# A change to a kernel

A Trainium2 kernel in raw Bass. Each change is traced through the code before it is run; then its result is given, and at the end why.

## The inputs

From the reference program:

~~~python
kernel_name = 'mk_dlrm_tower_d1_rec_r8_bd6c0c'
~~~

The reference program's inputs, by name, type and shape:

~~~text
dense_ctx: float32 [2048, 16]
ids: int32 [2048, 40]
tbl_0: float32 [1250, 32]
tbl_1: float32 [125000, 32]
tbl_2: float32 [125000, 32]
tbl_3: float32 [1000, 32]
tbl_4: float32 [1250, 32]
tbl_5: float32 [12500, 32]
tbl_6: float32 [12500, 32]
tbl_7: float32 [12500, 32]
tbl_8: float32 [1250, 32]
tbl_9: float32 [1250, 32]
tbl_10: float32 [12500, 32]
tbl_11: float32 [125000, 32]
tbl_12: float32 [1250, 32]
tbl_13: float32 [1000, 32]
tbl_14: float32 [1250, 32]
tbl_15: float32 [1250, 32]
tbl_16: float32 [125000, 32]
tbl_17: float32 [1000, 32]
tbl_18: float32 [1250, 32]
tbl_19: float32 [12500, 32]
tbl_20: float32 [12500, 32]
tbl_21: float32 [1000, 32]
tbl_22: float32 [12500, 32]
tbl_23: float32 [12500, 32]
tbl_24: float32 [1000, 32]
tbl_25: float32 [1250, 32]
tbl_26: float32 [1000, 32]
tbl_27: float32 [12500, 32]
tbl_28: float32 [12500, 32]
tbl_29: float32 [1250, 32]
tbl_30: float32 [12500, 32]
tbl_31: float32 [1000, 32]
tbl_32: float32 [125000, 32]
tbl_33: float32 [1250, 32]
tbl_34: float32 [1000, 32]
tbl_35: float32 [1000, 32]
tbl_36: float32 [1250, 32]
tbl_37: float32 [1250, 32]
tbl_38: float32 [1250, 32]
tbl_39: float32 [1000, 32]
W_top1: float32 [796, 512]
b_top1: float32 [512]
W_top2: float32 [512, 256]
b_top2: float32 [256]
W_top3: float32 [256, 1]
L0_rec_W: float32 [780, 32, 32]
~~~

## The kernel

This version passes the check below. Lines that stand in the diff are not repeated here, as marked.

~~~python
from contextlib import ExitStack
import numpy as np
import concourse.bass as bass
from concourse import mybir
B, F, D = 2048, 40, 32
P = 128
NB = 256
G = B // NB
T = NB // P
FC = P // D
C = F // FC
PARTS = 4
NCTX = 16
N1, N2 = 512, 256
M1, M2 = N1 // P, N2 // P
UNITS = [(ci, cj) for cj in range(C) for ci in range(cj + 1)]
NU = len(UNITS)
START = [c * (c + 1) // 2 for c in range(C + 1)]
UPB = 8
NZ = (NU + 1 + UPB - 1) // UPB
SLOTS = 5
SPLITS = 5
TILES = 2 * C + FC * (NU - C)
# ... lines 24 to 33 stand in the diff
    full = u - cj
    return 2 * cj + q if ci == cj else 2 * C + FC * full + q
def split_of(u):
    return tile_of(u, 0) // (FC * SU)
def fields_of(u, q, s):
    ci, cj = UNITS[u]
    if ci == cj:
        return FC * cj + (s + 1 + q) % FC, FC * cj + s
    return FC * ci + q, FC * cj + s
# ... lines 43 to 56 stand in the diff
        def ps(name, shape, dt):
# ... lines 58 to 75 stand in the diff
        ctx_t = sb("ctx_t", [P, NB], F32)
        w1_s = sb("w1_s", [P, NZ, N1], F32)
        w2_s = sb("w2_s", [P, M1, N2], F32)
        w3_s = sb("w3_s", [P, M2], F32)
        b1_s = sb("b1_s", [P, M1], F32)
        b2_s = sb("b2_s", [P, M2], F32)
        h1 = sb("h1", [P, M1, NB], F32)
        h2 = sb("h2", [P, M2, NB], F32)
        y_s = sb("y_s", [1, NB], F32)
# ... lines 85 to 93 stand in the diff
        gathered = [sem(f"gathered{s}") for s in range(SLOTS)]
# ... lines 95 to 107 stand in the diff
        y_ready = sem("y_ready")
        multiplied = sem("multiplied")
        reduced = sem("reduced")
        ctx_added = sem("ctx_added")
        z_copied = sem("z_copied")
        ctx_loaded = sem("ctx_loaded")
# ... lines 114 to 120 stand in the diff
                pool.wait_ge(ids_ready[c], g * 16 + 16)
                if not first or c >= SLOTS:
                    pool.wait_ge(transposed, g * C + (c - SLOTS + 1))
                pool.sem_inc(chunk_begun, 1)
                for t in range(T):
                    for f in range(FC):
                        k = t * FC + f
                        pool.indirect_dma_start(
                            out=rows[:, slot, t, f * D:(f + 1) * D], out_offset=None,
                            in_=tables[FC * c + f],
                            in_offset=bass.IndirectOffsetOnAxis(ap=idx[:, c, k:k + 1], axis=0),
                        ).then_inc(gathered[slot], 16)
        def gathered_value(g, c):
            per = 16 * T * FC
            return g * (per * C // SLOTS) + per * (c // SLOTS + 1)
        @block.gpsimd
        def _(pool):
            gather_group(pool, 0, True)
            with pool.Fori(1, G) as g:
                gather_group(pool, g, False)
        @block.sync
# ... lines 142 to 155 stand in the diff
                sp.wait_ge(gathered[c % SLOTS], gathered_value(g, c))
                sp.dma_start(idx[:, c, :], ids[:, bass.ds(g + 1, 1), c, :].rearrange("p a k -> p (a k)")).then_inc(ids_ready[c], 16)
            def load_ctx(g):
                sp.dma_start(ctx_t[0:NCTX, :], ctx[:, bass.ds(g * NB, NB)]).then_inc(ctx_loaded, 16)
# ... lines 160 to 178 stand in the diff
            sp.dma_start(w3_s[:, :], w3).then_inc(mlp_weights, 16)
            sp.dma_start(b1_s[:, :], b1).then_inc(mlp_weights, 16)
            sp.dma_start(b2_s[:, :], b2).then_inc(mlp_weights, 16)
            for c in range(C // 2, C):
                reload_ids(0, c)
            with sp.Fori(1, G - 1) as g:
                sp.wait_ge(ctx_added, g)
                load_ctx(g)
                for c in range(C // 2):
                    reload_ids(g, c)
                store_y(g - 1, bank_x_uses(g) + Y_USES)
                for c in range(C // 2, C):
                    reload_ids(g, c)
# ... lines 192 to 222 stand in the diff
            if ci == 0:
                v.wait_ge(stack_ready, g * C + (cj + 1))
            v.wait_ge(y_ready, g * NU + (p + 1))
            if p >= 2:
                v.wait_ge(reduced, g * NU + (p - 1))
            elif p == 0 and not first:
                v.wait_ge(reduced, g * NU)
            nc.vector.tensor_tensor(
# ... lines 231 to 278 stand in the diff
                a.wait_ge(multiplied, g * NU + START[c - SLOTS + 1])
            elif not young:
                a.wait_ge(multiplied, g * NU - NU + START[c + C - SLOTS + 1])
            nc.scalar.activation(x_chunk[:, c % SLOTS, :], p_x[:, 0:NB], ACT.Copy).then_inc(bank_x_read, 1)
            if not young:
# ... lines 284 to 295 stand in the diff
                nc.scalar.activation(h1[:, i, :], p_x[:, 0:NB], ACT.Relu,
                                     bias=b1_s[:, i:i + 1]).then_inc(bank_x_read, 1)
            elif i < M1 + M2:
                m = i - M1
                nc.scalar.activation(h2[:, m, :], p_x[:, 0:NB], ACT.Relu,
                                     bias=b2_s[:, m:m + 1]).then_inc(bank_x_read, 1)
            else:
# ... lines 303 to 340 stand in the diff
            scalar_group(a, G - 1, last=True)
            for i in range(PIECES):
                piece_out(a, G - 1, i, False)
        def transpose_chunk(t, n, c, bank_uses, young):
            t.wait_ge(x_low, n + 1)
            if not (young and c == 0):
# ... lines 347 to 359 stand in the diff
                t.wait_ge(stack_ready, g * C + (cj + 1))
            if first and (p == 0 or split_of(p) > max(split_of(u) for u in range(p))):
                t.wait_ge(s_placed[split_of(p)], N_PLACED)
            if p >= 2:
                t.wait_ge(multiplied, g * NU + (p - 1))
            elif p == 0 and not first:
                t.wait_ge(multiplied, g * NU)
            for q in range(n_tiles(p)):
# ... lines 368 to 383 stand in the diff
            if m == 0 and k >= 2:
                t.wait_ge(z_copied, g * NZ + (k - 1))
            elif p == 0 and not first:
                t.wait_ge(z_copied, g * NZ)
            t.wait_ge(multiplied, g * NU + (p + 1))
            for q in range(n_tiles(p)):
                begin = not any(n_tiles(u) > q for u in range(UPB * k, p))
                end = k < NZ - 1 and not any(n_tiles(u) > q for u in range(p + 1, UPB * (k + 1)))
                last = nc.tensor.matmul(p_z[D * q:D * q + D, k % 2, 0:NB], sel_s[:, m, :],
                                        prod[:, p % 2, q, :], start=begin, stop=end)
            last.then_inc(reduced, 1)
        def add_ctx(t, g):
            t.wait_ge(ctx_loaded, g * 16 + 16)
            for q in range(FC):
                last = nc.tensor.matmul(p_z[D * q:D * q + D, (NZ - 1) % 2, 0:NB], selc_s[:, q, :], ctx_t[:, :],
                                        start=False, stop=True)
            last.then_inc(ctx_added, 1)
        def dense_piece(t, g, i, bank_uses):
            if i == 0:
                t.wait_ge(z_copied, g * NZ + NZ)
            t.wait_ge(bank_x_read, bank_uses)
            if i < M1:
                for k in range(NZ):
                    last = nc.tensor.matmul(p_x[:, 0:NB], w1_s[:, k, i * P:(i + 1) * P], z[:, k, :],
                                            start=k == 0, stop=k == NZ - 1)
            elif i < M1 + M2:
                m = i - M1
                for k in range(M1):
                    last = nc.tensor.matmul(p_x[:, 0:NB], w2_s[:, k, m * P:(m + 1) * P], h1[:, k, :],
                                            start=k == 0, stop=k == M1 - 1)
            else:
                for k in range(M2):
                    last = nc.tensor.matmul(p_x[0:1, 0:NB], w3_s[:, k:k + 1], h2[:, k, :],
                                            start=k == 0, stop=k == M2 - 1)
            last.then_inc(piece_done, 1)
# ... lines 419 to 430 stand in the diff
                interact(t, g, p, first)
            reduce(t, g, NU - 2, first)
            reduce(t, g, NU - 1, first)
            add_ctx(t, g)
# ... lines 435 to 446 stand in the diff
            t.wait_ge(mlp_weights, 16 * 5)
            with t.Fori(1, G - 1) as g:
                tensor_group(t, g)
            uses = tensor_group(t, G - 1, last=True)
            for i in range(PIECES):
                dense_piece(t, G - 1, i, uses + i)
def _layouts():
    pair_of = {}
    for i in range(F):
        for j in range(i + 1, F):
            pair_of[i, j] = pair_of[j, i] = len(pair_of) // 2
    tile_pairs = np.zeros((TILES, FC), np.int64)
    z_pair = np.full(NZ * P, -1, np.int64)
    seen = set()
    for u in range(NU):
        for q in range(n_tiles(u)):
            for s in range(FC):
                pair = pair_of[fields_of(u, q, s)]
                tile_pairs[tile_of(u, q), s] = pair
                if pair not in seen:
                    seen.add(pair)
                    z_pair[(u // UPB) * P + D * q + FC * (u % UPB) + s] = pair
    for r in range(NCTX):
        z_pair[(NU // UPB) * P + D * (r // FC) + FC * (NU % UPB) + r % FC] = F * (F - 1) // 2 + r
    sel = np.zeros((P, UPB, D), np.float32)
    for s in range(FC):
        for m in range(UPB):
            sel[D * s:D * s + D, m, FC * m + s] = 1
# ... lines 475 to 485 stand in the diff
    w = w.reshape(CU, FC, FC, D, D)
    w1 = np.zeros((NZ * P, N1), np.float32)
    w1[z_pair >= 0] = a["W_top1"][z_pair[z_pair >= 0]]
    arrays = {
        "ids_in": ids,
        "ctx_in": a["dense_ctx"].T,
        "w_in": w.transpose(1, 3, 0, 2, 4).reshape(P, CU, P),
        "wt_in": w.transpose(1, 4, 0, 2, 3).reshape(P, CU, P),
        "w1_in": w1.reshape(NZ, P, N1).transpose(1, 0, 2),
        "b1_in": a["b_top1"].reshape(M1, P).T,
        "w2_in": a["W_top2"].reshape(M1, P, N2).transpose(1, 0, 2),
        "b2_in": a["b_top2"].reshape(M2, P).T,
# ... lines 498 to 503 stand in the diff
    arrays = {k: np.ascontiguousarray(v) for k, v in {**arrays, **tables}.items()}
    nc = bacc.Bacc("TRN2", target_bir_lowering=False, num_devices=1)
    aps = {k: nc.dram_tensor(k, v.shape, mybir.dt.from_np(v.dtype), kind="ExternalInput").ap()
# ... lines 507 to 513 stand in the diff
~~~

## The check

Each version is built for the chip and then run in the instruction-level simulator with its race detector on. The run must end, and the outputs must be finite and agree with the reference within bounds. A version can fail by a data race, a semaphore race, a deadlock, NaN or inf, wrong values, a read of memory that it has not written, or a refusal by the build. The simulator fills memory that was never written with NaN and refuses most reads of bytes that still belong to an earlier tile. The race detector takes semaphore waits and drains, with what follows from them, as order. Queue order serves between TensorE's matmuls and transposes, except in the row-tile case below; on another engine it does not order a compute instruction's write after an earlier compute instruction's read, whatever the distance. It also counts as data races, when nothing orders them, two engines on one PSUM bank and 32-partition quadrant, reads included; two matmuls from different row tiles of one tiling mode into one bank and quadrant; and two Pool instructions in which different Q7 cores both read or both write the same 16 partitions, the cores being counted from each operand's start partition. A wait on an engine's compute instruction covers its earlier compute instructions. Most reads of SBUF or PSUM bytes last written under another tensor's name are refused, padding included.

## Change 1, to the kernel above

~~~diff
--- before.py
+++ after.py
@@ -24,10 +24,18 @@
 CU = TILES // FC
 SU = CU // SPLITS
 PIECES = M1 + M2 + 1
-F32, BF16, I32, U32 = mybir.dt.float32, mybir.dt.bfloat16, mybir.dt.int32, mybir.dt.uint32
+NS = 16
+EXPONENT = 0x7F800000
+TINY = 2.0 ** -60
+X_EXP, S_EXP = 13, 12
+F32, F16, BF16 = mybir.dt.float32, mybir.dt.float16, mybir.dt.bfloat16
+I32, U32 = mybir.dt.int32, mybir.dt.uint32
+AX = mybir.AxisListType
 ALU, ACT = mybir.AluOpType, mybir.ActivationFunctionType
-LEAD_H, LEAD_R, LEAD_L, LEAD_T = 6, 5, 4, 3
-PIECE_AT = {1: 0, 2: 1, 4: 2, 5: 3, 6: 4, 8: 5, 9: 6}
+LEAD_S, LEAD_L, LEAD_T = 6, 4, 3
+PIECE_AT = {1: 0, 2: 1, 4: 2, 5: 3, 9: 4, 10: 5, 11: 6}
+TURN_AT = {UPB * k + 6: k for k in range(NZ - 1)} | {49: NZ - 1}
+UNDO_AT = {UPB * k + 8 - (k > 0): k for k in range(NZ - 1)} | {50: NZ - 1}
 SPLIT_AT = {-6: 0, -5: 1, 1: 2, 7: 3, 18: 4}
 def tile_of(u, q):
     ci, cj = UNITS[u]
@@ -43,14 +51,24 @@
 def n_tiles(u):
     return 2 if UNITS[u][0] == UNITS[u][1] else FC
 EARLY = sum(START[c] < LEAD_T for c in range(C))
-Y_USES = PIECES + sum(0 <= START[c] - LEAD_T <= max(PIECE_AT) for c in range(C))
-def bank_x_uses(g):
-    return g * (C + PIECES) + (EARLY - PIECES)
 def chunks_at(p, lead):
     own = [(c, False) for c in range(C) if START[c] - lead == p]
     nxt = [(c, True) for c in range(C) if START[c] - lead + NU == p]
     return own + nxt
-def build(nc, ids, ctx, w, wt, w1, b1, w2, b2, w3, sel, selc, eyef, tables, out):
+def bank_x_steps(p, first=False, last=False):
+    steps = [("chunk", c, nxt) for c, nxt in chunks_at(p, LEAD_T) if not (nxt and last)]
+    steps += [("turn", TURN_AT[p], False)] if p in TURN_AT else []
+    steps += [("undo", UNDO_AT[p], False)] if p in UNDO_AT else []
+    steps += [("dense", PIECE_AT[p], False)] if p in PIECE_AT and not first else []
+    return steps
+USES = sum(len(bank_x_steps(p)) for p in range(NU))
+Y_USES = sum(len(bank_x_steps(p)) for p in range(max(PIECE_AT) + 1))
+def bank_x_uses(g):
+    return g * USES + (EARLY - PIECES)
+def undo_use(k, first, last):
+    steps = [step for p in range(NU) for step in bank_x_steps(p, first, last)]
+    return steps.index(("undo", k, False)) + 1
+def build(nc, ids, ctx, w, wt, w1, b1, w2, b2, w3, sel, selc, sel_undo, undo_rows, eyef, tables, out):
     with ExitStack() as stack:
         def sb(name, shape, dt):
             return stack.enter_context(nc.sbuf_tensor(name, shape, dt))
@@ -58,18 +76,30 @@
             return stack.enter_context(nc.psum_tensor(name, shape, dt))
         def sem(name):
             return stack.enter_context(nc.semaphore(name))
-        s_first = sb("s_first", [P, TILES, P], BF16)
-        s_second = sb("s_second", [P, TILES, P], BF16)
-        w_sum = sb("w_sum", [P, SU, P], F32)
-        w_swapped = sb("w_swapped", [P, SU, P], F32)
-        s_h = sb("s_h", [P, 2, SU, P], BF16)
-        s_m = sb("s_m", [P, 2, SU, P], BF16)
-        s_l = sb("s_l", [P, 2, SU, P], BF16)
+        s_parts = sb("s_parts", [P, TILES, P], F16)
+        w_sum = sb("w_sum", [P, CU, P], F32)
+        w_swapped = sb("w_swapped", [P, CU, P], F32)
+        s_h = sb("s_h", [P, 2, SU, P], F16)
+        s_l = sb("s_l", [P, 2, SU, P], F16)
+        w_max = sb("w_max", [P, SPLITS + 1], F32)
+        w_max_all = sb("w_max_all", [1, 3], F32)
+        ones = sb("ones", [1, P], F32)
+        s_power = sb("s_power", [P, 1], F32)
+        s_scale = sb("s_scale", [P, 1], F32)
+        undo_rows_s = sb("undo_rows_s", [NS, 2], F32)
+        undo_scale = sb("undo_scale", [NS, 1], F32)
+        sel_undo_f = sb("sel_undo_f", [NS, NZ, P], F32)
+        sel_undo_s = sb("sel_undo_s", [NS, NZ, P], BF16)
+        x_max = sb("x_max", [P, 2, T], F32)
+        x_clamped = sb("x_clamped", [P, 2, T], F32)
+        x_power = sb("x_power", [P, T, NS], F32)
+        x_scale = sb("x_scale", [P, 2, T], F32)
+        powers_t = sb("powers_t", [NS, NB], BF16)
+        undo = sb("undo", [P, 2, NB], F32)
         idx = sb("idx", [P, C, T * FC], I32)
         rows = sb("rows", [P, SLOTS, T, P], F32)
-        parts = sb("parts", [P, 2, T * FC, PARTS, D], BF16)
-        rest = sb("rest", [P, 2, T * FC, D], F32)
-        x_stack = sb("x_stack", [P, F, NB], BF16)
+        parts = sb("parts", [P, 2, T, FC, 2, D], F16)
+        x_stack = sb("x_stack", [P, F, NB], F16)
         x_chunk = sb("x_chunk", [P, SLOTS, NB], F32)
         prod = sb("prod", [P, 2, FC, NB], F32)
         z = sb("z", [P, NZ, NB], F32)
@@ -85,9 +115,9 @@
         sel_s = sb("sel_s", [P, UPB, D], F32)
         selc_s = sb("selc_s", [P, FC, D], F32)
         eye_f = sb("eye_f", [P, P], F32)
-        eye_b = sb("eye_b", [P, P], BF16)
+        eye_h = sb("eye_h", [P, P], F16)
         p_y = ps("p_y", [P, 2, FC, NB], F32)
-        p_stack = ps("p_stack", [P, FC, NB], BF16)
+        p_stack = ps("p_stack", [P, FC, NB], F16)
         p_x = ps("p_x", [P, 512], F32)
         p_z = ps("p_z", [P, 2, 512], F32)
         ids_ready = [sem(f"ids_ready{c}") for c in range(C)]
@@ -95,13 +125,18 @@
         chunk_begun = sem("chunk_begun")
         consts = sem("consts")
         mlp_weights = sem("mlp_weights")
-        w_loaded = sem("w_loaded")
-        s_summed, s_high, s_rest, s_mid, s_parts = (sem(n) for n in
-                                                    ("s_summed", "s_high", "s_rest", "s_mid", "s_parts"))
+        w_loaded = [sem(f"w_loaded{k}") for k in range(SPLITS)]
+        wt_loaded = [sem(f"wt_loaded{k}") for k in range(SPLITS)]
+        w_maxed, w_turned, w_power_known, s_power_out, s_scaled = (
+            sem(n) for n in ("w_maxed", "w_turned", "w_power_known", "s_power_out", "s_scaled"))
+        s_summed, s_high, s_low = (sem(n) for n in ("s_summed", "s_high", "s_low"))
+        vector_step = sem("vector_step")
         s_placed = [sem(f"s_placed{k}") for k in range(SPLITS)]
         zeroed = sem("zeroed")
         eye_cast = sem("eye_cast")
-        x_high, x_rest, x_mid, x_low = (sem(n) for n in ("x_high", "x_rest", "x_mid", "x_low"))
+        x_maxed, x_scaled, x_high, x_low = (sem(n) for n in ("x_maxed", "x_scaled", "x_high", "x_low"))
+        x_clamp, x_powered = sem("x_clamp"), sem("x_powered")
+        turned, undo_made, undo_cast = (sem(n) for n in ("turned", "undo_made", "undo_cast"))
         transposed = sem("transposed")
         stack_ready = sem("stack_ready")
         bank_x_read = sem("bank_x_read")
@@ -114,7 +149,7 @@
         piece_done = sem("piece_done")
         y_stored = sem("y_stored")
         block = stack.enter_context(nc.Block())
-        N_PLACED = 16 * 6 * FC
+        N_PLACED = 16 * PARTS * FC
         def gather_group(pool, g, first):
             for c in range(C):
                 slot = c % SLOTS
@@ -142,14 +177,10 @@
         def _(sp):
             for c in range(C):
                 sp.dma_start(idx[:, c, :], ids[:, 0, c, :]).then_inc(ids_ready[c], 16)
-            def load_w(k):
-                sp.dma_start(w_sum[:, :, :], w[:, k * SU:(k + 1) * SU, :]).then_inc(w_loaded, 16)
-                sp.dma_start(w_swapped[:, :, :], wt[:, k * SU:(k + 1) * SU, :]).then_inc(w_loaded, 16)
             def place(k):
                 for q in range(FC):
-                    for dst, row, src in ((s_first, 0, s_h), (s_first, 1, s_h), (s_first, 2, s_h),
-                                          (s_first, 3, s_m), (s_second, 0, s_l), (s_second, 1, s_m)):
-                        tiles = dst[D * row:D * row + D, FC * SU * k:FC * SU * (k + 1), :]
+                    for row, src in enumerate((s_h, s_h, s_l, s_l)):
+                        tiles = s_parts[D * row:D * row + D, FC * SU * k:FC * SU * (k + 1), :]
                         sp.dma_start(tiles.rearrange("p (u q) n -> p u q n", q=FC)[:, :, q, :],
                                      src[D * q:D * q + D, k % 2, :, :]).then_inc(s_placed[k], 16)
             def reload_ids(g, c):
@@ -160,19 +191,24 @@
             def store_y(g, uses):
                 sp.wait_ge(bank_x_read, uses)
                 sp.dma_start(out[:, bass.ds(g * NB, NB)], y_s[:, :]).then_inc(y_stored, 16)
-            load_w(0)
+            for k in range(SPLITS):
+                sp.dma_start(w_sum[:, k * SU:(k + 1) * SU, :],
+                             w[:, k * SU:(k + 1) * SU, :]).then_inc(w_loaded[k], 16)
             sp.dma_start(eye_f[:, :], eyef).then_inc(consts, 16)
             sp.dma_start(sel_s[:, :, :], sel).then_inc(consts, 16)
             sp.dma_start(selc_s[:, :, :], selc).then_inc(consts, 16)
+            sp.dma_start(sel_undo_f[:, :, :], sel_undo).then_inc(consts, 16)
+            sp.dma_start(undo_rows_s[:, :], undo_rows).then_inc(consts, 16)
+            for k in range(SPLITS):
+                sp.dma_start(w_swapped[:, k * SU:(k + 1) * SU, :],
+                             wt[:, k * SU:(k + 1) * SU, :]).then_inc(wt_loaded[k], 16)
             sp.wait_ge(zeroed, 1)
             load_ctx(0)
             for k in range(SPLITS):
-                sp.wait_ge(s_parts, k + 1)
-                if k + 1 < SPLITS:
-                    load_w(k + 1)
                 if k == SPLITS - 1:
                     for c in range(C // 2):
                         reload_ids(0, c)
+                sp.wait_ge(s_low, k + 1)
                 place(k)
             sp.dma_start(w1_s[:, :, :], w1).then_inc(mlp_weights, 16)
             sp.dma_start(w2_s[:, :, :], w2).then_inc(mlp_weights, 16)
@@ -192,31 +228,81 @@
             sp.wait_ge(ctx_added, G - 1)
             load_ctx(G - 1)
             store_y(G - 2, bank_x_uses(G - 1) + Y_USES)
-            store_y(G - 1, G * (C + PIECES))
+            store_y(G - 1, G * USES)
             sp.wait_ge(y_stored, 16 * G)
+        steps = [0]
+        def in_turn(v, instruction):
+            steps[0] += 1
+            instruction.then_inc(vector_step, 1)
+            v.wait_ge(vector_step, steps[0])
+        def s_scale_step(v):
+            for k in range(SPLITS):
+                v.wait_ge(w_loaded[k], 16)
+                in_turn(v, nc.vector.tensor_reduce(w_max[:, k:k + 1],
+                                                   w_sum[:, k * SU:(k + 1) * SU, :].rearrange("p t n -> p (t n)"),
+                                                   AX.X, ALU.max, apply_absolute_value=True))
+            nc.vector.tensor_reduce(w_max[:, SPLITS:SPLITS + 1], w_max[:, 0:SPLITS], AX.X,
+                                    ALU.max).then_inc(w_maxed, 1)
+            v.wait_ge(w_turned, 1)
+            in_turn(v, nc.vector.tensor_reduce(w_max_all[:, 0:1], p_z[0:1, 1, 0:P], AX.X, ALU.max))
+            in_turn(v, nc.vector.tensor_scalar(w_max_all[:, 1:2], w_max_all[:, 0:1], TINY, None, ALU.max))
+            nc.vector.tensor_scalar(w_max_all[:, 2:3].bitcast(I32), w_max_all[:, 1:2].bitcast(I32),
+                                    EXPONENT, None, ALU.bitwise_and).then_inc(w_power_known, 1)
+            v.wait_ge(s_power_out, 1)
+            in_turn(v, nc.vector.tensor_copy(s_power[:, :], p_z[:, 1, 256:257]))
+            nc.vector.tensor_scalar(s_scale[:, :].bitcast(I32), s_power[:, :].bitcast(I32), -1.0,
+                                    float((254 + S_EXP) << 23), ALU.mult, ALU.add).then_inc(s_scaled, 1)
+            v.wait_ge(consts, 16 * 5)
+            in_turn(v, nc.vector.scalar_tensor_tensor(undo_scale[:, :], undo_rows_s[:, 0:1], s_power[0:NS, 0:1],
+                                                      undo_rows_s[:, 1:2], ALU.mult, ALU.add))
+            nc.vector.tensor_scalar(sel_undo_s[:, :, :], sel_undo_f[:, :, :], undo_scale[:, 0:1], None,
+                                    ALU.mult).then_inc(undo_cast, 1)
         def split_s_vector(v, k):
-            nc.vector.memset(s_second[2 * D:P, FC * SU * k:FC * SU * (k + 1), :]
-                             .rearrange("p t n -> p (t n)").bitcast(U32), 0).then_inc(zeroed, 1)
-            v.wait_ge(w_loaded, 32 * (k + 1))
-            nc.vector.tensor_tensor(w_sum[:, :, :], w_sum[:, :, :], w_swapped[:, :, :],
+            piece = slice(k * SU, (k + 1) * SU)
+            v.wait_ge(wt_loaded[k], 16)
+            nc.vector.tensor_tensor(w_sum[:, piece, :], w_sum[:, piece, :], w_swapped[:, piece, :],
                                     ALU.add).then_inc(s_summed, 1)
             v.wait_ge(s_high, k + 1)
-            nc.vector.tensor_tensor(w_sum[:, :, :], w_sum[:, :, :], s_h[:, k % 2, :, :],
-                                    ALU.subtract).then_inc(s_rest, 1)
-            v.wait_ge(s_mid, k + 1)
             if k >= 2:
                 v.wait_ge(s_placed[k - 2], N_PLACED)
-            nc.vector.tensor_tensor(s_l[:, k % 2, :, :], w_sum[:, :, :], s_m[:, k % 2, :, :],
-                                    ALU.subtract).then_inc(s_parts, 1)
-        def x_rest_step(v, n, c):
+            nc.vector.scalar_tensor_tensor(
+                s_l[:, k % 2, :, :].rearrange("p t n -> p (t n)"),
+                w_sum[:, piece, :].rearrange("p t n -> p (t n)"), s_scale[:, 0:1],
+                s_h[:, k % 2, :, :].rearrange("p t n -> p (t n)"), ALU.mult, ALU.subtract).then_inc(s_low, 1)
+        def x_scale_step(v, g, n, c, young, turns):
+            v.wait_ge(gathered[c % SLOTS], gathered_value(g, c))
+            if not (young and c < 2):
+                v.wait_ge(x_low, n - 1)
+            nc.vector.tensor_reduce(x_max[:, c % 2, :], rows[:, c % SLOTS, :, :], AX.X, ALU.max,
+                                    apply_absolute_value=True).then_inc(x_maxed, 1)
+            v.wait_ge(x_maxed, n + 1)
+            nc.vector.tensor_scalar(x_clamped[:, c % 2, :], x_max[:, c % 2, :], TINY, None,
+                                    ALU.max).then_inc(x_clamp, 1)
+            v.wait_ge(x_clamp, n + 1)
+            if turns is not None:
+                v.wait_ge(turned, turns)
+            nc.vector.tensor_scalar(x_power[:, :, c].bitcast(I32), x_clamped[:, c % 2, :].bitcast(I32),
+                                    EXPONENT, None, ALU.bitwise_and).then_inc(x_powered, 1)
+            v.wait_ge(x_powered, n + 1)
+            nc.vector.tensor_scalar(x_scale[:, c % 2, :].bitcast(I32), x_power[:, :, c].bitcast(I32), -1.0,
+                                    float((254 + X_EXP) << 23), ALU.mult, ALU.add).then_inc(x_scaled, 1)
+        def x_low_step(v, n, c):
             v.wait_ge(x_high, n + 1)
-            nc.vector.tensor_tensor(rest[:, c % 2, :, :],
-                                    rows[:, c % SLOTS, :, :].rearrange("p t (f d) -> p (t f) d", f=FC),
-                                    parts[:, c % 2, :, 0, :], ALU.subtract).then_inc(x_rest, 1)
-        def x_low_step(v, n, c):
-            v.wait_ge(x_mid, n + 1)
-            nc.vector.tensor_tensor(parts[:, c % 2, :, 2, :], rest[:, c % 2, :, :], parts[:, c % 2, :, 1, :],
-                                    ALU.subtract).then_inc(x_low, 1)
+            for t in range(T):
+                last = nc.vector.scalar_tensor_tensor(
+                    parts[:, c % 2, t, :, 1, :], rows[:, c % SLOTS, t, :].rearrange("p (f d) -> p f d", f=FC),
+                    x_scale[:, c % 2, t:t + 1], parts[:, c % 2, t, :, 0, :], ALU.mult, ALU.subtract)
+            last.then_inc(x_low, 1)
+        def z_out(v, g, k, first, last):
+            v.wait_ge(bank_x_read, (EARLY if first else bank_x_uses(g)) + undo_use(k, first, last))
+            if k < NZ - 1:
+                v.wait_ge(reduced, g * NU + UPB * (k + 1))
+            else:
+                v.wait_ge(ctx_added, g + 1)
+            if k == 0 and not first:
+                v.wait_ge(piece_done, g * PIECES - PIECES + M1)
+            nc.vector.tensor_tensor(z[:, k, :], p_z[:, k % 2, 0:NB], undo[:, k % 2, :],
+                                    ALU.mult).then_inc(z_copied, 1)
         def product(v, g, p, first):
             ci, cj = UNITS[p]
             nt = n_tiles(p)
@@ -231,48 +317,58 @@
                 prod[:, p % 2, 0:nt, :], p_y[:, p % 2, 0:nt, :],
                 x_chunk[:, cj % SLOTS, :].unsqueeze(1).broadcast_to([P, nt, NB]),
                 ALU.mult).then_inc(multiplied, 1)
-        def vector_prepare(v, g, p, last):
+        def turns_before(g, p):
+            k = sum(at < p for at in TURN_AT)
+            return g * NZ + k if k or not isinstance(g, int) or g else None
+        def vector_prepare(v, g, p, first, last):
             for c, nxt in chunks_at(p, LEAD_L):
                 if not (nxt and last):
                     x_low_step(v, (g + 1) * C + c if nxt else g * C + c, c)
-            for c, nxt in chunks_at(p, LEAD_R):
+            for c, nxt in chunks_at(p, LEAD_S):
                 if not (nxt and last):
-                    x_rest_step(v, (g + 1) * C + c if nxt else g * C + c, c)
+                    gg = g + 1 if nxt else g
+                    x_scale_step(v, gg, gg * C + c, c, first and not nxt, turns_before(g, p))
         def vector_group(v, g, first=False, last=False):
             for p in range(NU):
                 if first and p in SPLIT_AT:
                     split_s_vector(v, SPLIT_AT[p])
-                vector_prepare(v, g, p, last)
+                vector_prepare(v, g, p, first, last)
                 product(v, g, p, first)
+                if p % UPB == 1 and p > UPB:
+                    z_out(v, g, p // UPB - 1, first, last)
+            z_out(v, g, NZ - 1, first, last)
         @block.vector
         def _(v):
             nc.vector.memset(ctx_t[:, :], 0.0).then_inc(zeroed, 1)
-            for p in range(-LEAD_H, 0):
+            nc.vector.memset(x_power[:, :, :], 1.0).then_inc(zeroed, 1)
+            nc.vector.memset(ones[:, :], 1.0).then_inc(zeroed, 1)
+            v.wait_ge(zeroed, 3)
+            s_scale_step(v)
+            for p in range(-LEAD_S, 0):
                 if p in SPLIT_AT:
                     split_s_vector(v, SPLIT_AT[p])
-                vector_prepare(v, 0, p, False)
+                vector_prepare(v, 0, p, True, False)
             vector_group(v, 0, first=True)
             with v.Fori(1, G - 1) as g:
                 vector_group(v, g)
             vector_group(v, G - 1, last=True)
         def split_s_scalar(a, k):
             a.wait_ge(s_summed, k + 1)
+            if k == 0:
+                a.wait_ge(s_scaled, 1)
             if k >= 2:
                 a.wait_ge(s_placed[k - 2], N_PLACED)
-            nc.scalar.activation(s_h[:, k % 2, :, :], w_sum[:, :, :], ACT.Copy).then_inc(s_high, 1)
-            a.wait_ge(s_rest, k + 1)
-            nc.scalar.activation(s_m[:, k % 2, :, :], w_sum[:, :, :], ACT.Copy).then_inc(s_mid, 1)
-        def x_high_step(a, g, n, c, young):
-            a.wait_ge(gathered[c % SLOTS], gathered_value(g, c))
+            nc.scalar.activation(s_h[:, k % 2, :, :], w_sum[:, k * SU:(k + 1) * SU, :], ACT.Copy,
+                                 scale=s_scale[:, 0:1]).then_inc(s_high, 1)
+        def x_high_step(a, n, c, young):
+            a.wait_ge(x_scaled, n + 1)
             if not (young and c < 2):
                 a.wait_ge(transposed, n - 1)
-            nc.scalar.activation(
-                parts[:, c % 2, :, 0:PARTS:PARTS - 1, :],
-                rows[:, c % SLOTS, :, :].rearrange("p t (f d) -> p (t f) d", f=FC)
-                .unsqueeze(2).broadcast_to([P, T * FC, 2, D]), ACT.Copy).then_inc(x_high, 1)
-        def x_mid_step(a, n, c):
-            a.wait_ge(x_rest, n + 1)
-            nc.scalar.activation(parts[:, c % 2, :, 1, :], rest[:, c % 2, :, :], ACT.Copy).then_inc(x_mid, 1)
+            for t in range(T):
+                last = nc.scalar.activation(parts[:, c % 2, t, :, 0, :],
+                                            rows[:, c % SLOTS, t, :].rearrange("p (f d) -> p f d", f=FC),
+                                            ACT.Copy, scale=x_scale[:, c % 2, t:t + 1])
+            last.then_inc(x_high, 1)
         def transposed_out(a, g, n, c, young):
             a.wait_ge(transposed, n + 1)
             if c >= SLOTS:
@@ -284,12 +380,14 @@
                 a.wait_ge(y_ready, g * NU - NU + START[C - 1] + c + 1)
             nc.scalar.activation(x_stack[:, FC * c:FC * (c + 1), :], p_stack[:, :, :],
                                  ACT.Copy).then_inc(stack_ready, 1)
-        def z_out(a, g, k):
-            if k < NZ - 1:
-                a.wait_ge(reduced, g * NU + UPB * (k + 1))
-            else:
-                a.wait_ge(ctx_added, g + 1)
-            nc.scalar.activation(z[:, k, :], p_z[:, k % 2, 0:NB], ACT.Copy).then_inc(z_copied, 1)
+        def powers_out(a, g, k):
+            a.wait_ge(turned, g * NZ + (k + 1))
+            nc.scalar.activation(powers_t[:, :], p_x[0:NS, 0:NB], ACT.Copy).then_inc(bank_x_read, 1)
+        def undo_out(a, g, k, first):
+            a.wait_ge(undo_made, g * NZ + (k + 1))
+            if not (first and k < 2):
+                a.wait_ge(z_copied, g * NZ + (k - 1))
+            nc.scalar.activation(undo[:, k % 2, :], p_x[:, 0:NB], ACT.Copy).then_inc(bank_x_read, 1)
         def piece_out(a, g, i, young):
             a.wait_ge(piece_done, g * PIECES + (i + 1))
             if i < M1:
@@ -303,38 +401,28 @@
                 if not young:
                     a.wait_ge(y_stored, g * 16)
                 nc.scalar.activation(y_s[:, :], p_x[0:1, 0:NB], ACT.Copy).then_inc(bank_x_read, 1)
-        def scalar_prepare(a, g, p, first, last):
-            for c, nxt in chunks_at(p, LEAD_T):
-                if not (nxt and last):
-                    gg = g + 1 if nxt else g
-                    transposed_out(a, gg, gg * C + c, c, first and not nxt)
-            for c, nxt in chunks_at(p, LEAD_R):
-                if not (nxt and last):
-                    x_mid_step(a, (g + 1) * C + c if nxt else g * C + c, c)
-            for c, nxt in chunks_at(p, LEAD_H):
-                if not (nxt and last):
-                    gg = g + 1 if nxt else g
-                    x_high_step(a, gg, gg * C + c, c, first and not nxt)
-        def scalar_group(a, g, first=False, last=False, second=False):
-            for p in range(NU):
+        def scalar_group(a, g, first=False, last=False, positions=range(NU)):
+            for p in positions:
                 if first and p in SPLIT_AT:
                     split_s_scalar(a, SPLIT_AT[p])
-                scalar_prepare(a, g, p, first, last)
-                if not first and p in PIECE_AT:
-                    piece_out(a, g - 1, PIECE_AT[p], False)
-                for k in range(NZ - 1):
-                    if p == UPB * k + UPB + 1:
-                        z_out(a, g, k)
-            z_out(a, g, NZ - 1)
+                for kind, i, nxt in bank_x_steps(p, first, last):
+                    if kind == "chunk":
+                        gg = g + 1 if nxt else g
+                        transposed_out(a, gg, gg * C + i, i, first and not nxt)
+                    elif kind == "turn":
+                        powers_out(a, g, i)
+                    elif kind == "undo":
+                        undo_out(a, g, i, first)
+                    else:
+                        piece_out(a, g - 1, i, False)
+                for c, nxt in chunks_at(p, LEAD_S):
+                    if not (nxt and last):
+                        x_high_step(a, (g + 1) * C + c if nxt else g * C + c, c, first and not nxt)
         @block.scalar
         def _(a):
-            a.wait_ge(consts, 48)
-            nc.scalar.activation(eye_b[:, :], eye_f[:, :], ACT.Copy).then_inc(eye_cast, 1)
-            for p in range(-LEAD_H, 0):
-                if p in SPLIT_AT:
-                    split_s_scalar(a, SPLIT_AT[p])
-                scalar_prepare(a, 0, p, True, False)
-            scalar_group(a, 0, first=True)
+            a.wait_ge(consts, 16 * 5)
+            nc.scalar.activation(eye_h[:, :], eye_f[:, :], ACT.Copy).then_inc(eye_cast, 1)
+            scalar_group(a, 0, first=True, positions=range(-LEAD_S, NU))
             a.wait_ge(mlp_weights, 16 * 5)
             with a.Fori(1, G - 1) as g:
                 scalar_group(a, g)
@@ -347,13 +435,27 @@
                 t.wait_ge(stack_ready, n)
                 t.wait_ge(bank_x_read, bank_uses)
             for s in range(T):
+                nc.tensor.transpose(p_x[:, s * P:(s + 1) * P], rows[:, c % SLOTS, s, :], eye_f[:, :])
+            for s in range(T):
                 for f in range(FC):
-                    nc.tensor.transpose(p_stack[:, f, s * P:(s + 1) * P],
-                                        parts[:, c % 2, s * FC + f, :, :].rearrange("p a d -> p (a d)"),
-                                        eye_b[:, :])
+                    for half in range(0, P, 2 * D):
+                        last = nc.tensor.transpose(p_stack[half:half + 2 * D, f, s * P:(s + 1) * P],
+                                                   parts[:, c % 2, s, f, :, :].rearrange("p a d -> p (a d)"),
+                                                   eye_h[:, :])
+            last.then_inc(transposed, 1)
+        def turn_powers(t, g, p, bank_uses, last_group):
+            done = sum(START[c] - LEAD_S <= p for c in range(C))
+            early = 0 if last_group else sum(START[c] - LEAD_S + NU <= p for c in range(C))
+            t.wait_ge(x_powered, g * C + (done + early))
+            t.wait_ge(bank_x_read, bank_uses)
             for s in range(T):
-                last = nc.tensor.transpose(p_x[:, s * P:(s + 1) * P], rows[:, c % SLOTS, s, :], eye_f[:, :])
-            last.then_inc(transposed, 1)
+                last = nc.tensor.matmul(p_x[0:NS, s * P:(s + 1) * P], x_power[:, s, :], eye_f[:, :],
+                                        start=True, stop=True)
+            last.then_inc(turned, 1)
+        def lay_out_undo(t, k, bank_uses):
+            t.wait_ge(bank_x_read, bank_uses)
+            nc.tensor.matmul(p_x[:, 0:NB], sel_undo_s[:, k, :], powers_t[:, :],
+                             start=True, stop=True).then_inc(undo_made, 1)
         def interact(t, g, p, first):
             ci, cj = UNITS[p]
             if ci == 0:
@@ -368,16 +470,13 @@
                 tile = tile_of(p, q)
                 if ci != cj:
                     x_i = x_stack[:, FC * ci + q, :]
-                    nc.tensor.matmul(p_y[:, p % 2, q, :], s_first[:, tile, :], x_i, start=True, stop=False)
-                    last = nc.tensor.matmul(p_y[:, p % 2, q, :], s_second[:, tile, :], x_i,
-                                            start=False, stop=True)
+                    last = nc.tensor.matmul(p_y[:, p % 2, q, :], s_parts[:, tile, :], x_i,
+                                            start=True, stop=True)
                 else:
-                    for weights, begin in ((s_first, True), (s_second, False)):
-                        for s in range(FC):
-                            x_i = x_stack[:, fields_of(p, q, s)[0], :]
-                            last = nc.tensor.matmul(p_y[D * s:D * s + D, p % 2, q, :],
-                                                    weights[:, tile, D * s:D * s + D], x_i,
-                                                    start=begin, stop=not begin)
+                    for s in range(FC):
+                        x_i = x_stack[:, fields_of(p, q, s)[0], :]
+                        last = nc.tensor.matmul(p_y[D * s:D * s + D, p % 2, q, :],
+                                                s_parts[:, tile, D * s:D * s + D], x_i, start=True, stop=True)
             last.then_inc(y_ready, 1)
         def reduce(t, g, p, first):
             k, m = p // UPB, p % UPB
@@ -419,12 +518,15 @@
         def tensor_group(t, g, first=False, last=False):
             uses = EARLY if first else bank_x_uses(g)
             for p in range(NU):
-                for c, nxt in chunks_at(p, LEAD_T):
-                    if not (nxt and last):
-                        transpose_chunk(t, (g + 1) * C + c if nxt else g * C + c, c, uses, False)
-                        uses = uses + 1
-                if not first and p in PIECE_AT:
-                    dense_piece(t, g - 1, PIECE_AT[p], uses)
+                for kind, i, nxt in bank_x_steps(p, first, last):
+                    if kind == "chunk":
+                        transpose_chunk(t, (g + 1) * C + i if nxt else g * C + i, i, uses, False)
+                    elif kind == "turn":
+                        turn_powers(t, g, p, uses, last)
+                    elif kind == "undo":
+                        lay_out_undo(t, i, uses)
+                    else:
+                        dense_piece(t, g - 1, i, uses)
                     uses = uses + 1
                 if p >= 2:
                     reduce(t, g, p - 2, first)
@@ -435,12 +537,18 @@
             return uses
         @block.tensor
         def _(t):
-            t.wait_ge(consts, 48)
+            t.wait_ge(consts, 16 * 5)
+            t.wait_ge(w_maxed, 1)
+            nc.tensor.matmul(p_z[0:1, 1, 0:P], w_max[:, SPLITS:SPLITS + 1], eye_f[:, :],
+                             start=True, stop=True).then_inc(w_turned, 1)
+            t.wait_ge(w_power_known, 1)
+            nc.tensor.matmul(p_z[:, 1, 256:257], ones[:, :], w_max_all[:, 2:3],
+                             start=True, stop=True).then_inc(s_power_out, 1)
             t.wait_ge(eye_cast, 1)
-            t.wait_ge(zeroed, 2)
+            t.wait_ge(undo_cast, 1)
             uses = 0
-            for p in range(-LEAD_H, 0):
-                for c, _nxt in chunks_at(p, LEAD_T):
+            for p in range(-LEAD_S, 0):
+                for _kind, c, _nxt in bank_x_steps(p, first=True):
                     transpose_chunk(t, c, c, uses, True)
                     uses += 1
             tensor_group(t, 0, first=True)
@@ -475,11 +583,20 @@
     selc = np.zeros((P, FC, D), np.float32)
     for r in range(NCTX):
         selc[r, r // FC, FC * (NU % UPB) + r % FC] = 1
-    return tile_pairs, z_pair, sel, selc
+    sel_undo = np.zeros((NS, NZ, P), np.float32)
+    for u in range(NU):
+        for q in range(FC):
+            first = D * q + FC * (u % UPB)
+            sel_undo[UNITS[u][0], u // UPB, first:first + FC] = 1
+            sel_undo[C, NU // UPB, D * q + FC * (NU % UPB):D * q + FC * (NU % UPB) + FC] = 1
+    undo_rows = np.zeros((NS, 2), np.float32)
+    undo_rows[:C, 0] = 2.0 ** -(X_EXP + S_EXP)
+    undo_rows[C:, 1] = 1
+    return tile_pairs, z_pair, sel, selc, sel_undo, undo_rows
 def kernel(**inputs):
     import concourse.bacc as bacc
     from concourse.bass_utils import run_bass_kernel_spmd
-    tile_pairs, z_pair, sel, selc = _layouts()
+    tile_pairs, z_pair, sel, selc, sel_undo, undo_rows = _layouts()
     a = {k: np.asarray(v) for k, v in inputs.items()}
     ids = a["ids"].reshape(G, T, P, C, FC).transpose(2, 0, 3, 1, 4).reshape(P, G, C, T * FC)
     w = a["L0_rec_W"][tile_pairs]
@@ -498,6 +615,8 @@
         "w3_in": a["W_top3"].reshape(M2, P).T,
         "sel_in": sel,
         "selc_in": selc,
+        "sel_undo_in": sel_undo,
+        "undo_rows_in": undo_rows,
         "eye_in": np.eye(P, dtype=np.float32),
     }
     tables = {f"table{f}_in": a[f"tbl_{f}"] for f in range(F)}
@@ -507,7 +626,8 @@
            for k, v in arrays.items()}
     out = nc.dram_tensor("y_out", (1, B), F32, kind="ExternalOutput").ap()
     build(nc, aps["ids_in"], aps["ctx_in"], aps["w_in"], aps["wt_in"], aps["w1_in"], aps["b1_in"],
-          aps["w2_in"], aps["b2_in"], aps["w3_in"], aps["sel_in"], aps["selc_in"], aps["eye_in"],
+          aps["w2_in"], aps["b2_in"], aps["w3_in"], aps["sel_in"], aps["selc_in"], aps["sel_undo_in"],
+          aps["undo_rows_in"], aps["eye_in"],
           [aps[f"table{f}_in"] for f in range(F)], out)
     r = run_bass_kernel_spmd(nc, [arrays], core_ids=[0])
     return r.results[0]["y_out"].reshape(B, 1)
~~~

### Trace

1. Hunks in order.
- Constants: LEAD_S/L/T = 6/4/3, new PIECE_AT, TURN_AT, UNDO_AT, NS = 16.
- `bank_x_steps`, USES, Y_USES, `undo_use`: one list of users of bank `p_x`.
- SBUF: `s_parts` (F16) replaces `s_first`/`s_second`; whole `w_sum`/`w_swapped`; scale, power and undo buffers; F16 `parts` and `x_stack`. PSUM: `p_stack` becomes F16.
- Semaphores: per-piece `w_loaded`/`wt_loaded`, `vector_step`, `x_*`, `turned`, `undo_made`, `undo_cast` and others.
- SP: loads up front, N_PLACED = 256, `place` with four rows, moved `reload_ids`.
- Vector: `s_scale_step`, `split_s_vector`, `x_scale_step`, `x_low_step`, and `z_out` moved from Scalar.
- Scalar: scaled casts, `powers_out`, `undo_out`.
- - Tensor: half transposes, `turn_powers`, `lay_out_undo`, one matmul per tile off the diagonal, two setup matmuls in `p_z` bank 1.
- Host: `sel_undo`, `undo_rows`.

2. Counts. C = 10, NU = 55, NZ = 7, START = 0,1,3,6,10,15,21,28,36,45. Own chunk steps fall at -3,-2,0,3,7,12,18,25,33,42, and next-group chunks at 52,53. Turns are at 6,14,22,30,38,46,49; undos at 8,15,23,31,39,47,50; dense pieces at 1,2,4,5,9,10,11. USES = 10+7+7+7 = 31. EARLY = 2. Group 0 uses 2+24 = 26 = 31+(2-7), which is `bank_x_uses(1)`. The last group reaches 7·31-5+29+7 = 248 = `G * USES`. Y_USES is 3+1+1+7 = 12, ending at piece 6. Tensor and Scalar walk the same list, so the counts agree.

3. Space. PSUM is 4+1+1+2 = 8 banks. SBUF: `s_parts` 51200, two weight buffers 51200, `s_h`/`s_l` 10240, `x_stack` 20480, `w1_s` 14336, `prod` 8192, `z` 7168; the rest brings it to roughly 199000 bytes per partition, against about 212992. It fits by more than 5 KiB.

4. Setup. Does any chain close on itself? Vector needs `w_loaded[k]`, then raises `w_maxed`. Tensor waits `consts` 80 and `w_maxed`, writes `p_z[0:1, 1, 0:P]`. Vector reads it after `w_turned`, with `in_turn` between dependent instructions. `w_power_known` orders that read before Tensor writes `p_z[:, 1, 256:257]`, and also covers the `ones` memset. Tensor then waits `undo_cast`, which follows the `s_power` copy, so the later reduce into bank 1 is ordered. `consts` gets five DMAs and every wait asks 80. No cycle appears.

5. Scale arithmetic. Exponent bits are e<<23, exact in fp32; 267·2^23 minus that is exact too. TINY keeps e ≥ 67, so the result is at most 200<<23, a legal int32. Scale is 2^(13-(e-127)), so |x| scaled is below 2^14; S, a sum of two, is below 2^14 with S_EXP 12. Both fit F16. Undo multiplies by 2^-25 · s_power · x_power. `bitwise_and` takes `EXPONENT` over I32 views; the Trainium skill says an immediate in raw-bit mode is a raw pattern. How the builder encodes it is not printed.

6. Parts. Each transpose of `[128, 64]` lands at `p_stack[half:half+64]` for half 0 and 64, giving rows h,l,h,l. `place` writes rows h,h,l,l. Contraction over 128 gives all four products. All four row blocks of `s_parts` are written, so dropping the zero memset leaves no unwritten weights. N_PLACED = 16·4·4 matches sixteen DMAs per split.

7. Split order. `split_s_scalar` waits `s_summed`, and `s_scaled` at k = 0; Vector's `s_low` waits `s_high`. Reuse of `s_h[k%2]` and `s_l[k%2]` waits `s_placed[k-2]`, and SP placed only after `s_low`, so Vector's read of `s_h` is covered too. At k = 4 SP first does `reload_ids(0, 0..4)`, which waits only on group 0's first five gathers, which wait on nothing later. Splits 2, 3, 4 are first needed at units 21, 32, 43 and prepared at 1, 7, 18.

8. Chunk pipeline. Scale positions: -6,-5,-3,0,4,9,15,22,30,39, next 49,50,52. Low positions: -4,-3,-1,2,6,11,17,24,32,41, next 51,52,54. Can Vector wait on its own future? Chunk 2 at -3 asks `x_low` 1, given at -4; chunk 9 at 39 asks chunk 7, at 24; next chunk 2 at 52 asks next chunk 0, at 51. Low steps run before scale steps, so all are earlier. `x_low` n-1 covers both engines' reads of `x_scale[c%2]`, since `x_low` itself waited on `x_high`. `rows` is freed by `transposed`, which follows `x_low`.

9. `x_power` against turns. The turn at 49 waits `x_powered` g·10+11, so it follows next chunk 0's write at 49; that write waits `turned` g·7+6, the turn at 46. Next chunk 1 at 50 waits g·7+7. Bank 6 holds units 48 to 54, with ci 3 to 9, so column 0 is free to change. At 22 the turn waits 8 powers while Vector's write at 22 asks only two turns: no cycle. In group 0 `turns` is None up to p = 6, where no turn has run and the first one waits for 5 powers. Unused columns hold 1.0, so `sel_undo` zeros meet finite values, and row C gives undo 1 for the context.

10. Suspicion: NZ is odd, so bank 6 and the next group's bank 0 share `undo[:, 0, :]`. `undo_out` for k = 0 waits `z_copied` g·7-1, which excludes the previous k = 6 reader. Is that a race? At p = 1, before the undo at 8, Scalar ran `piece_out(g-1, 0)` after `piece_done`; that dense piece waited `z_copied` for all seven: `t.wait_ge(z_copied, g * NZ + NZ)`. The read is ordered. For k = 1 the prior user is k = 5, and for k ≥ 2 it is k-2; both are covered.

11. `powers_t`: `lay_out_undo` waits for every earlier bank use, `powers_out` included. The next `powers_out` follows `undo_out` on Scalar, which waited `undo_made`. `z[:, 0, :]` is rewritten at 9 after `piece_done` g·7-3, the four layer-1 pieces.

12. `z_out` on Vector: k = 0 after product 9 asks `reduced` 8, and Tensor reduced unit 7 at step 9 before interact 9. Reduce of unit 16, at step 18, asks `z_copied` 1, given at Vector 9. k = 5 at 49 asks undo 5, at 47; k = 6 asks undo 6, at 50, whose Scalar wait is z_out(4), at 41. No cycle. Bank reads of `p_z` precede its reuse.

13. Legality. Vector operands all start at partition 0, and `z_out` has one PSUM input. F16 transposes write F16 runs of even length. `turn_powers` and `lay_out_undo` start at row 0, and `p_x` uses are separated by `bank_x_read`. GpSimd gains no operand.

14. Forecast. No ordering, value or space fault was found. The riskiest new access is the `undo[:, 0, :]` rewrite at a group turn, closed by `t.wait_ge(z_copied, g * NZ + NZ)` through `piece_done`. What remains open is the builder's treatment of the integer immediate and of `scale` as an operand with Copy. The version is expected to pass.

Verdict before the run: it passes the check (chance of passing: 83 in 100).

### Result

The version passed the check.

## Why change 1 passed

A near version deadlocked:

~~~text
DeadlockException: Deadlock detected!
simulate(): machine quiescent with 5 timeline(s) still parked — deadlock:
  The program has branches, so an instruction said to be still to come may never run.
  Core 0: DVE is stuck at I-1010 (EventSemaphore, just before kernel.py:302): undo_copied (Sem153) is 0 and must be >= 1. Nothing found on this core adds to it.
  Core 0: ACT is stuck at I-2121 (EventSemaphore, just before kernel.py:376): transposed (Sem155) is 5 and must be >= 6. PE I-2862 (Matmult, kernel.py:440) would add 1, but comes 18 instructions after I-2844, where PE is stuck; 24 more instructions would add to it.
[cut]
~~~

From that version to this one:

~~~diff
--- before.py
+++ after.py
@@ -66,4 +66,7 @@
 def bank_x_uses(g):
     return g * USES + (EARLY - PIECES)
+def undo_use(k, first, last):
+    steps = [step for p in range(NU) for step in bank_x_steps(p, first, last)]
+    return steps.index(("undo", k, False)) + 1
 def build(nc, ids, ctx, w, wt, w1, b1, w2, b2, w3, sel, selc, sel_undo, undo_rows, eyef, tables, out):
     with ExitStack() as stack:
@@ -134,6 +137,5 @@
         x_maxed, x_scaled, x_high, x_low = (sem(n) for n in ("x_maxed", "x_scaled", "x_high", "x_low"))
         x_clamp, x_powered = sem("x_clamp"), sem("x_powered")
-        turned, powers_copied, undo_made, undo_copied, undo_cast = (
-            sem(n) for n in ("turned", "powers_copied", "undo_made", "undo_copied", "undo_cast"))
+        turned, undo_made, undo_cast = (sem(n) for n in ("turned", "undo_made", "undo_cast"))
         transposed = sem("transposed")
         stack_ready = sem("stack_ready")
@@ -292,6 +294,6 @@
                     x_scale[:, c % 2, t:t + 1], parts[:, c % 2, t, :, 0, :], ALU.mult, ALU.subtract)
             last.then_inc(x_low, 1)
-        def z_out(v, g, k, first):
-            v.wait_ge(undo_copied, g * NZ + (k + 1))
+        def z_out(v, g, k, first, last):
+            v.wait_ge(bank_x_read, (EARLY if first else bank_x_uses(g)) + undo_use(k, first, last))
             if k < NZ - 1:
                 v.wait_ge(reduced, g * NU + UPB * (k + 1))
@@ -334,6 +336,6 @@
                 product(v, g, p, first)
                 if p % UPB == 1 and p > UPB:
-                    z_out(v, g, p // UPB - 1, first)
-            z_out(v, g, NZ - 1, first)
+                    z_out(v, g, p // UPB - 1, first, last)
+            z_out(v, g, NZ - 1, first, last)
         @block.vector
         def _(v):
@@ -442,7 +444,7 @@
                                                    eye_h[:, :])
             last.then_inc(transposed, 1)
-        def turn_powers(t, g, p, bank_uses):
+        def turn_powers(t, g, p, bank_uses, last_group):
             done = sum(START[c] - LEAD_S <= p for c in range(C))
-            early = sum(START[c] - LEAD_S + NU <= p for c in range(C))
+            early = 0 if last_group else sum(START[c] - LEAD_S + NU <= p for c in range(C))
             t.wait_ge(x_powered, g * C + (done + early))
             t.wait_ge(bank_x_read, bank_uses)
@@ -521,5 +523,5 @@
                         transpose_chunk(t, (g + 1) * C + i if nxt else g * C + i, i, uses, False)
                     elif kind == "turn":
-                        turn_powers(t, g, p, uses)
+                        turn_powers(t, g, p, uses, last)
                     elif kind == "undo":
                         lay_out_undo(t, i, uses)
~~~

The riskiest point is that `z_out` must wait for a count that exists. `undo_out` ends in a single `.then_inc(bank_x_read, 1)`, and here Vector learns of the undo copy through `bank_x_read`. `undo_use` turns position into that count. In group 0 the `p_x` steps are chunks 2 and 3, turn 0, chunk 4, undo 0, so the fifth; with EARLY 2 the wait is 7. In group 1 undo 0 is the ninth step, so 26 + 9 = 35. Scalar walks the same list, so both are met.

The near version waited `v.wait_ge(undo_copied, g * NZ + (k + 1))`. The message says DVE needs 1, has 0, and nothing adds to it. DVE parks at the first `z_out`, after product 9. Chunk 5's low step is at position 11, so `x_low` stays at 5. PE is then likely held at I-2844 before chunk 5's transposes, and I-2862 would have raised `transposed` to the 6 that ACT awaits.

The same edit mends a later fault, masked and not run: in the last group the turn at 49 would have waited 70 + 10 + 1 = 81 of at most 80 `x_powered`. `early = 0 if last_group` makes it 80. Rule, from code and message: a wait for a count that the semaphore does not yet have needs an increment that reaches it.

On a chip. No chip run of this version is shown, and a pass in the simulator leaves that open.

The trace in hindsight. The forecast was right. Steps 2 and 12 carry it: the shared list of bank steps and the `z_out` order. Step 12 took "asks undo 5" as given and did not recount `undo_use`; the counts 7 and 35 bear `undo_use` out for undo 0. Step 9 is false for the last group: "The turn at 49 waits `x_powered` g·10+11" would be 81 there; the code gives 80. The other recounted numbers hold. Step 5 left the encoding of the `bitwise_and` immediate open, and step 14 that and `scale` with Copy; the pass settles both for this build and simulator only. Step 7's unit numbers rest partly on `tile_of`, whose printed lines give 21, 32 and 43.

To carry over. When a change moves a wait onto a semaphore shared by a scheduled list of users, recount the awaited value for the first, a middle and the last group, and check that each awaited semaphore has an increment that reaches it.
